# A change to a kernel

A Trainium2 kernel in raw Bass. Each change is traced through the code before it is run; then its result is given, and at the end why.

## The inputs

From the reference program:

~~~python
kernel_name = 'mk_xattn_ffn_d1_seqx_r2_80f759'
_drawn_inputs = setup_inputs
def setup_inputs(seed: int=0):
    np.random.seed(seed)
    _w = jnp.asarray
    def _rec_inputs():
        import jax
        import jax.numpy as jnp
        _rk = jax.random.key(seed)
        x = -0.000125 + 0.9999 * jax.random.normal(jax.random.fold_in(_rk, 1), (8, 100, 512), jnp.float32)
        _lenS = 100 - jax.random.randint(jax.random.fold_in(_rk, 7), (8,), 0, max(1, 100 // 4) + 1, jnp.int32)
        _lenS2 = 722 - jax.random.randint(jax.random.fold_in(_rk, 8), (8,), 0, max(1, 722 // 4) + 1, jnp.int32)
        _ctx_1024P = jax.random.normal(jax.random.fold_in(_rk, 11), (8, 16, 512), jnp.float32)
        _ctx_1024c = jax.random.dirichlet(jax.random.fold_in(_rk, 511), 0.3 * jnp.ones((16,), jnp.float32), (8, 722))
        _ctx_1024t = jnp.einsum('bsk,bkd->bsd', _ctx_1024c, _ctx_1024P)
        _ctx_1024t = _ctx_1024t * jax.lax.rsqrt(jnp.mean(jnp.square(_ctx_1024t)) + 1e-12) * 0.953939
        ctx_1024 = -1.78809e-06 + 0.0312453 * (_ctx_1024t + 0.3 * jax.random.normal(jax.random.fold_in(_rk, 611), (8, 722, 512), jnp.float32))
        return (x, ctx_1024)
    x, ctx_1024 = _rec_inputs()
    def _L0_xattn_setup():
        import jax, jax.numpy as jnp
        import numpy as np
        E, T, H, F = (16, 1024, 512, 2048)
        key = jax.random.key(seed)
        kx, k1, k2, k3 = jax.random.split(key, 4)
        s = 1.0 / np.sqrt(H)
        return {'x': jax.random.normal(kx, (E, T, H), dtype=jnp.float32), 'w1': jax.random.normal(k1, (E, F, H), dtype=jnp.float32) * s, 'v1': jax.random.normal(k2, (E, F, H), dtype=jnp.float32) * s, 'w2': jax.random.normal(k3, (E, F, H), dtype=jnp.float32) * s}
    _L0_xattn_all = _L0_xattn_setup()
    _L0_xattn_in = {k: v for k, v in _L0_xattn_all.items() if k in ()}
    del _L0_xattn_all
    def _L0_ffn_setup():
        import jax, jax.numpy as jnp
        import numpy as np
        B, S, D, F, E = (2, 1024, 512, 1024, 16)
        key = jax.random.key(seed)
        k = jax.random.split(key, 4)
        scale1 = float(np.sqrt(2.0 / D))
        scale2 = float(np.sqrt(2.0 / F))
        return {'h': jax.random.normal(k[0], (B, S, D), dtype=jnp.float32), 'router_w': jax.random.normal(k[1], (D, E), dtype=jnp.float32) * (1.0 / np.sqrt(D)), 'w1': jax.random.normal(k[2], (E, D, F), dtype=jnp.float32) * scale1, 'b1': jnp.zeros((E, F), dtype=jnp.float32), 'w2': jax.random.normal(k[3], (E, F, D), dtype=jnp.float32) * scale2, 'b2': jnp.zeros((E, D), dtype=jnp.float32)}
    _L0_ffn_all = _L0_ffn_setup()
    _L0_ffn_in = {k: v for k, v in _L0_ffn_all.items() if k in ('router_w', 'w1', 'b1', 'w2', 'b2')}
    del _L0_ffn_all
    return {'x': x, 'ctx_1024': ctx_1024, 'L0_ffn_router_w': _L0_ffn_in['router_w'], 'L0_ffn_w1': _L0_ffn_in['w1'], 'L0_ffn_b1': _L0_ffn_in['b1'], 'L0_ffn_w2': _L0_ffn_in['w2'], 'L0_ffn_b2': _L0_ffn_in['b2']}
def setup_inputs(seed=0):
    import zlib
    import numpy as np
    out = dict(_drawn_inputs(seed))
    spreads = {'L0_ffn_b1': (0.0, 0.416), 'L0_ffn_b2': (0.0, 0.407)}
    factors = {}
    for name, (base, spread) in spreads.items():
        noise = np.random.default_rng([zlib.crc32(name.encode()), seed]).standard_normal(out[name].shape)
        drawn = base * np.exp(spread * noise) if base else spread * noise
        out[name] = jnp.asarray(drawn.astype(out[name].dtype))
    for name, factor in factors.items():
        out[name] = (out[name] * factor).astype(out[name].dtype)
    return out
~~~

## The kernel

This version passes the check below. Parts that the changes do not touch are left out, as marked.

~~~python
# ... lines 1 to 4 stand in the diff
F32 = mybir.dt.float32
I32 = mybir.dt.int32
U32 = mybir.dt.uint32
ALU = mybir.AluOpType
ACT = mybir.ActivationFunctionType
AX = mybir.AxisListType
P = 128
NB, T, D, S = 8, 100, 512, 722
E, F = 16, 1024
TOK = NB * T
KD = D // P
KF = F // P
SC = -(-S // P)
CW = [min(P, S - P * c) for c in range(SC)]
# ... lines 19 to 27 stand in the diff
C_ID, C_ONE = 0, P
C_TRI = C_ONE + P
C_EM = C_TRI + T
# ... lines 31 to 55 left out
def build(nc, x, ctx_main, ctx_rest, router, w1, b1, w2, b2, consts, out):
    t_rows = nc.dram_tensor("t_rows", (TOK, D), F32).ap()
    xw_rows = nc.dram_tensor("xw_rows", (2 * TOK, XW), F32).ap()
    xw_by_token = xw_rows.rearrange("(n h) d -> n h d", h=2)
    out_halves = out.rearrange("b t (h d) -> (b t h) d", h=2)
    with ExitStack() as stack:
        def sb(name, shape, dt=F32):
            return stack.enter_context(nc.sbuf_tensor(name, shape, dt))
        def sem(name):
            return stack.enter_context(nc.semaphore(name))
        def sems(name, n):
            return [sem(f"{name}{i}") for i in range(n)]
        W1 = sb("W1", [P, SLOTS, KD, F])
        W2 = sb("W2", [P, SLOTS, KF, D])
# ... lines 70 to 83 stand in the diff
        bn_t, ag_t, ve_t, rs_t = sb("bn_t", [T, 6]), sb("ag_t", [T, 2]), sb("ve_t", [T, 1]), sb("rs_t", [T, 1])
        top, cand, who, gate = sb("top", [T, 1]), sb("cand", [T, E]), sb("who", [T, 1]), sb("gate", [T, 1])
        hot, hot_sum, hot_all = sb("hot", [T, E]), sb("hot_sum", [T, E]), sb("hot_all", [T, NB, E])
        rank_tmp, rank, over = sb("rank_tmp", [T, E]), sb("rank", [T, 1]), sb("over", [T, NTHR])
        quot, quot_all, rest = sb("quot", [T, 1]), sb("quot_all", [T, NB]), sb("rest", [T, 1])
        row_hot = sb("row_hot", [T, NB, BLK])
        cnt_over = ctxT[:, 0, 0:E * NTHR].rearrange("p (e n) -> p e n", e=E)
        before = ctxT[:, 1, 0:E * E].rearrange("p (e n) -> p e n", e=E)
        start_tok = ctxT[0:T, 2, 0:NB * E].rearrange("p (b e) -> p b e", b=NB)
        blk_hot = ctxT[0:T, 3, 0:NB * NCOL].rearrange("p (b n) -> p b n", b=NB)
# ... lines 94 to 113 stand in the diff
        thr = con[:, C_THR:C_THR + NTHR]
        rows64, blks = con[0:T, C_PM:C_PM + BLK], con[0:T, C_BLK:C_BLK + NCOL]
        tok_low = con[0:T, C_TOK:C_TOK + NB]
# ... lines 117 to 134 stand in the diff
            sem(n) for n in ("s_hid", "s_x2", "s_top", "s_cand", "s_who", "s_hot"))
        s_sum, s_rank, s_over, s_quot, s_rest, s_rowhot, s_gate = (
            sem(n) for n in ("s_sum", "s_rank", "s_over", "s_quot", "s_rest", "s_rowhot", "s_gate"))
        s_table, s_blkhot, s_ids, s_g0 = sem("s_table"), sem("s_blkhot"), sem("s_ids"), sem("s_g0")
        s_table2, s_yb_used, s_y_free = sem("s_table2"), sem("s_yb_used"), sem("s_y_free")
        s_apart_v, s_apart_p = sem("s_apart_v"), sem("s_apart_p")
        s_bps, s_hp, s_hTp, s_y = sem("s_bps"), sem("s_hp"), sem("s_hTp"), sem("s_y")
        s_w1_used, s_w2_used = sem("s_w1_used"), sem("s_w2_used")
# ... lines 143 to 231 stand in the diff
                last.then_inc(signal, 1)
            def logits(b):
                pe.wait_ge(s_tT, b + 1)
# ... lines 235 to 293 stand in the diff
            pe.wait_ge(s_blkhot, 1)
            for h in range(2):
                for b in range(NB):
# ... lines 297 to 309 stand in the diff
                    for h in range(2):
                        last = nc.tensor.matmul(p_y[BLK * h:BLK * h + BLK, 0:HD], hT[:, 2 * (c % 4) + c // 4, :],
# ... lines 312 to 321 stand in the diff
                    for h in range(2):
                        last = nc.tensor.matmul(p_h[BLK * h:BLK * h + BLK, :], blkT[:, k, :],
                                                W1[:, slot, k, D * h:D * h + D],
                                                start=(k == 0), stop=(k == KD - 1))
                last.then_inc(s_hp, 1)
                transpose_block(j + 1, s_w1_used if first else None)
                if before_slot is not None:
                    second_layer(j - 1, before_slot)
                pe.wait_ge(s_hc, j + 1)
                for c in range(4):
                    last = nc.tensor.transpose(p_hT[:, P * c:P * c + P], h_pre[:, P * c:P * c + P], ident)
                    if c == 0 and first and before_slot is not None:
# ... lines 334 to 342 stand in the diff
            second_layer(last, (E - 1) % SLOTS)
        @block.scalar
# ... lines 345 to 379 stand in the diff
            gate_tanh(NB - 1)
            def copy_block(j):
                act.wait_ge(s_bps, j + 1)
                nc.scalar.copy(blkT[:, :, :], p_blk[:, :].rearrange("p (k t) -> p k t", k=KD)[:, :, 0:BLK]).then_inc(s_blkT, 1)
# ... lines 384 to 391 left out
        def _(dve):
            def apart():
                dve.sem_inc(s_apart_v, 1)
            def norm(b, src, bn, ag, ve, rs, s_bn, s_ag, s_ve, s_rs, dst, signal):
                nc.vector.bn_stats(bn[:, :], src).then_inc(s_bn, 1)
                dve.wait_ge(s_bn, b + 1)
                apart()
                nc.vector.bn_aggr(ag[:, :], bn[:, :]).then_inc(s_ag, 1)
                dve.wait_ge(s_ag, b + 1)
# ... lines 401 to 409 stand in the diff
                dve.wait_ge(s_top, b + 1)
                nc.vector.scalar_tensor_tensor(out=cand[:, :], in0=p_lg[0:T, 0:E], scalar=top[:, 0:1], in1=e_low,
                                               op0=ALU.is_ge, op1=ALU.mult).then_inc(s_cand, 1)
                dve.wait_ge(s_cand, b + 1)
                nc.vector.tensor_reduce(who[:, :], cand[:, :], AX.X, ALU.min).then_inc(s_who, 1)
                dve.wait_ge(s_who, b + 1)
# ... lines 416 to 422 stand in the diff
                nc.vector.tensor_tensor(hot_sum[:, :], hot_sum[:, :], hot[:, :], ALU.add).then_inc(s_sum, 1)
                dve.wait_ge(s_rank, b + 1)
                nc.vector.tensor_scalar(over[:, :], thr[0:T], rank[:, 0:1], None, ALU.is_le).then_inc(s_over, 1)
                dve.wait_ge(s_over, b + 1)
                nc.vector.tensor_reduce(quot[:, :], over[:, :], AX.X, ALU.add).then_inc(s_quot, 1)
                dve.wait_ge(s_quot, b + 1)
                nc.vector.scalar_tensor_tensor(out=rest[:, :], in0=quot[:, :], scalar=-float(BLK), in1=rank[:, :],
                                               op0=ALU.mult, op1=ALU.add).then_inc(s_rest, 1)
                nc.vector.tensor_scalar(quot_all[:, bass.ds(b, 1)], quot[:, :], 1.0, None, ALU.mult)
                dve.wait_ge(s_rest, b + 1)
# ... lines 433 to 469 stand in the diff
            dve.wait_ge(s_table2, 1)
            nc.vector.tensor_reduce(extra[:, :], cnt_over, AX.X, ALU.add).then_inc(s_table2, 1)
# ... lines 472 to 475 left out
            nc.vector.tensor_reduce(start[:, :], before, AX.X, ALU.add).then_inc(s_table2, 1)
            dve.wait_ge(s_table2, 4)
            nc.vector.tensor_tensor(start[:, :], start[:, :], e_num, ALU.add).then_inc(s_table2, 1)
            dve.wait_ge(s_table2, 5)
            dve.wait_ge(s_rowhot, 2 * NB)
            nc.vector.tensor_tensor(start_tok, hot_all[:, :, :], start[0:T, :].unsqueeze(1).to_broadcast([T, NB, E]),
                                    ALU.mult).then_inc(s_table2, 1)
# ... lines 483 to 487 left out
            nc.vector.tensor_reduce(blk_of[:, :], start_tok, AX.X, ALU.add).then_inc(s_table2, 1)
            dve.wait_ge(s_table2, 7)
            nc.vector.tensor_tensor(blk_of[:, :], blk_of[:, :], quot_all[:, :], ALU.add).then_inc(s_table2, 1)
# ... lines 491 to 498 left out
            nc.vector.tensor_scalar(id_tok[:, :], p_rk[:, 0:NCOL], float(TOK), None, ALU.add).then_inc(s_ids, 1)
            nc.vector.tensor_scalar(id_half[:, :], p_rk[:, 0:NCOL], 2.0, halves, ALU.mult, ALU.add).then_inc(s_ids, 1)
# ... lines 501 to 522 stand in the diff
            last = blocks_of_experts(dve, unit)
            finish(last, (E - 1) % SLOTS)
        @block.gpsimd
        def _(pool):
            def apart():
                pool.sem_inc(s_apart_p, 1)
# ... lines 529 to 598 stand in the diff
    def laid(a, shape, order):
        return np.ascontiguousarray(np.transpose(np.reshape(np.asarray(a), shape), order))
# ... lines 601 to 620 left out
~~~

## The check

Each version is built for the chip and then run in the instruction-level simulator with its race detector on. The run must end, and the outputs must be finite and agree with the reference within bounds. A version can fail by a data race, a semaphore race, a deadlock, NaN or inf, wrong values, a read of memory that it has not written, or a refusal by the build. The simulator fills memory that was never written with NaN and refuses most reads of bytes that still belong to an earlier tile.

## Change 1, to the kernel above

~~~diff
--- before.py
+++ after.py
@@ -1,4 +1,5 @@
 from contextlib import ExitStack
+from itertools import chain
 import numpy as np
 import concourse.bass as bass
 from concourse import mybir
@@ -19,9 +20,10 @@
 SA = 3 * P
 BLK = 64
 MAXB = E - 1 + -(-(TOK - E + 1) // BLK)
-NCOL = MAXB + 1
+NCOL = MAXB + 2
 NTHR = TOK // BLK
-SLOTS = 4
+SLOTS = 3
+RING = 3
 HD = D // 2
 XW = HD + 1
 EPS = 1e-5
@@ -70,14 +72,14 @@
         con = sb("con", [P, C_ALL])
         rw = sb("rw", [P, KD, E])
         b1s = sb("b1s", [P, E, KF])
-        xin = sb("xin", [T, 2, D])
-        work = sb("work", [P, 2 * SC * D])
+        xin = sb("xin", [T, RING, D])
+        work = sb("work", [P, RING * SC * D])
         ctxT = sb("ctxT", [P, KD, S])
         xn = sb("xn", [T, D])
         xnT = sb("xnT", [P, KD, T])
         hid = sb("hid", [T, S])
         hidT = sb("hidT", [P, SC, T])
-        xw = sb("xw", [T, 2, 2, XW])
+        xw = sb("xw", [T, RING, 2, XW])
         tn = sb("tn", [T, D])
         tT = sb("tT", [P, KD, T])
         bn_x, ag_x, ve_x, rs_x = sb("bn_x", [T, 6]), sb("ag_x", [T, 2]), sb("ve_x", [T, 1]), sb("rs_x", [T, 1])
@@ -94,20 +96,22 @@
         extra, start, blk_of = sb("extra", [P, E]), sb("start", [P, E]), sb("blk_of", [T, NB])
         ends = sb("ends", [P, E + 1], I32)
         id_tok, id_half = sb("id_tok", [P, NCOL], U32), sb("id_half", [P, NCOL], U32)
-        at_t, at_x, at_out = sb("at_t", [P, 1], U32), sb("at_x", [P, 1], U32), sb("at_out", [P, 1], U32)
-        cxs = [work[:, SC * D * i:SC * D * (i + 1)].rearrange("p (c d) -> p c d", c=SC) for i in range(2)]
+        at_t, at_x, at_out = ([sb(f"{n}{i}", [P, 1], U32) for i in range(2)] for n in ("at_t", "at_x", "at_out"))
+        cxs = [work[:, SC * D * i:SC * D * (i + 1)].rearrange("p (c d) -> p c d", c=SC) for i in range(RING)]
         used = [0]
         def part2(n):
             used[0] += n
-            assert used[0] <= 2 * SC * D
+            assert used[0] <= RING * SC * D
             return work[:, used[0] - n:used[0]]
-        g_t = part2(D)
-        g_x = part2(XW)
+        g_t = [part2(D) for _ in range(2)]
+        g_x2 = part2(2 * XW)
+        g_x = [g_x2[:, XW * i:XW * i + XW] for i in range(2)]
         blkT = part2(KD * BLK).rearrange("p (k t) -> p k t", k=KD)
         h_pre = part2(D)
         hT = part2(KF * BLK).rearrange("p (c t) -> p c t", c=KF)
         y_b = part2(HD)
-        y_out = part2(HD)
+        y_out2 = part2(2 * HD)
+        y_out = [y_out2[:, HD * i:HD * i + HD] for i in range(2)]
         b2s = part2(SLOTS * HD).rearrange("p (s d) -> p s d", s=SLOTS)
         ident, ones = con[:, C_ID:C_ID + P], con[:, C_ONE:C_ONE + P]
         tri, e_low = con[0:T, C_TRI:C_TRI + T], con[0:T, C_EM:C_EM + E]
@@ -117,18 +121,20 @@
         e_before = con[:, C_LT:C_LT + E * E].rearrange("p (e n) -> p e n", e=E)
         e_num, halves, neg_half = con[:, C_E:C_E + E], con[:, C_HALF:C_HALF + 1], con[0:T, C_NH:C_NH + 1]
         bank = [stack.enter_context(nc.psum_tensor(f"bank{i}", [P, 512], F32)) for i in range(8)]
-        p_xa, p_xb, p_t, p_att, p_lg, p_rk = bank[0], bank[1], bank[2], bank[5], bank[6], bank[7]
-        p_c = bank[3:5]
+        p_xa, p_xb, p_t, p_att, p_lg = bank[0], bank[1], bank[2], bank[6], bank[7]
+        p_rk = p_lg[:, 64:128]
+        p_c = bank[3:6]
         p_h, p_hT, p_blk, p_y = bank[0], bank[1], bank[2], bank[5]
         s_con, s_out0 = sem("s_con"), sem("s_out0")
-        s_x, s_ctx = sems("s_x", 2), sems("s_ctx", 2)
+        s_x, s_ctx = sems("s_x_in", RING), sems("s_ctx", RING)
         s_w1, s_w2, s_b2 = sems("s_w1", SLOTS), sems("s_w2", SLOTS), sems("s_b2", SLOTS)
-        s_trow, s_xwrow = sem("s_trow"), sems("s_xwrow", 2)
+        s_trow, s_xwrow = sem("s_trow"), sems("s_xwrow", RING)
         s_x1ps, s_tps, s_cps, s_lgps = sem("s_x1ps"), sem("s_tps"), sem("s_cps"), sem("s_lgps")
         s_hps, s_xnps, s_att, s_rkps = sem("s_hps"), sem("s_xnps"), sem("s_att"), sem("s_rkps")
         s_cntps, s_idps = sem("s_cntps"), sem("s_idps")
-        s_gelu, s_tT, s_ctxT, s_hidT = sem("s_gelu"), sem("s_tT"), sem("s_ctxT"), sem("s_hidT")
+        s_gelu, s_tT, s_ctxA, s_hidT = sem("s_gelu"), sem("s_tT"), sem("s_ctxA"), sem("s_hidT")
         s_tanh, s_xnT = sem("s_tanh"), sem("s_xnT")
+        s_ctxD = sem("s_ctxD")
         s_bnx, s_agx, s_vex, s_rsx, s_xn = (sem(n) for n in ("s_bnx", "s_agx", "s_vex", "s_rsx", "s_xn"))
         s_bnt, s_agt, s_vet, s_rst, s_t = (sem(n) for n in ("s_bnt", "s_agt", "s_vet", "s_rst", "s_t"))
         s_hid, s_x2, s_top, s_cand, s_who, s_hot = (
@@ -143,89 +149,92 @@
         s_blkT, s_act = sem("s_blkT"), sem("s_act")
         s_hc, s_hb, s_yb, s_yo = sem("s_hc"), sem("s_hb"), sem("s_yb"), sem("s_yo")
         s_at_t, s_at_x, s_at_out = sem("s_at_t"), sem("s_at_x"), sem("s_at_out")
-        s_gt, s_gx, s_done = sem("s_gt"), sem("s_gx"), sem("s_done")
+        s_gt, s_gx, s_done = sems("s_gt", 2), sem("s_gx"), sem("s_done")
         block = stack.enter_context(nc.Block())
         def batches(eng, step):
-            step(0, 0, True, False)
-            with eng.Fori(0, (NB - 2) // 2) as i:
-                for u in range(2):
-                    step(2 * i + (1 + u), (1 + u) % 2, False, False)
-            step(NB - 1, (NB - 1) % 2, False, True)
+            step(0, 0, 0, True, False)
+            with eng.Fori(0, (NB - 2) // RING) as i:
+                for u in range(RING):
+                    step(RING * i + (1 + u), i + (1 + u) // RING, (1 + u) % RING, False, False)
+            step(NB - 1, (NB - 1) // RING, (NB - 1) % RING, False, True)
         def last_block(eng):
             return eng.value_load(ends[0:1, E:E + 1], min_val=E - 1, max_val=MAXB - 1)
         def blocks_of_experts(eng, unit):
-            def rest_of(e, slot, first, end):
+            def rest_of(e, rnd, slot, first, end):
                 with eng.If(end > first + 1):
                     with eng.Fori(first + 1, end) as j:
-                        unit(j, e, slot, slot, False)
-            def expert(e, slot):
+                        unit(j, e, rnd, slot, slot, False)
+            def expert(e, rnd, slot):
                 first = eng.value_load(ends[0:1, bass.ds(e - 1, 1)], min_val=1, max_val=MAXB - 1)
                 end = eng.value_load(ends[0:1, bass.ds(e, 1)], min_val=2, max_val=MAXB)
-                unit(first, e, slot, (slot - 1) % SLOTS, True)
-                rest_of(e, slot, first, end)
+                unit(first, e, rnd, slot, (slot - 1) % SLOTS, True)
+                rest_of(e, rnd, slot, first, end)
             end = eng.value_load(ends[0:1, 0:1], min_val=1, max_val=MAXB - E + 1)
-            unit(0, 0, 0, None, True)
-            rest_of(0, 0, 0, end)
+            unit(0, 0, 0, 0, None, True)
+            rest_of(0, 0, 0, 0, end)
             with eng.Fori(0, (E - 1) // SLOTS) as g:
                 for s in range(SLOTS):
-                    expert(SLOTS * g + (1 + s), (1 + s) % SLOTS)
-            for e in range(1 + SLOTS * ((E - 1) // SLOTS), E):
-                expert(e, e % SLOTS)
+                    expert(SLOTS * g + (1 + s), g + (1 + s) // SLOTS, (1 + s) % SLOTS)
+            assert (E - 1) % SLOTS == 0
             return last_block(eng)
         @block.sync
         def _(sp):
             def load_batch(b):
-                sp.dma_start(xin[:, b % 2, :], x[b]).then_inc(s_x[b % 2], 16)
-                sp.dma_start(cxs[b % 2][:, 0:SC - 1, :], ctx_main[b]).then_inc(s_ctx[b % 2], 16)
-                sp.dma_start(cxs[b % 2][0:CW[-1], SC - 1, :], ctx_rest[b]).then_inc(s_ctx[b % 2], 16)
+                r = b % RING
+                sp.dma_start(xin[:, r, :], x[b]).then_inc(s_x[r], 16)
+                sp.dma_start(cxs[r][:, 0:SC - 1, :], ctx_main[b]).then_inc(s_ctx[r], 16)
+                sp.dma_start(cxs[r][0:CW[-1], SC - 1, :], ctx_rest[b]).then_inc(s_ctx[r], 16)
+            def load_half(dst, src, signal):
+                n = dst.shape[1] // 2
+                for h in range(2):
+                    sp.dma_start(dst[:, n * h:n * h + n], src[:, n * h:n * h + n]).then_inc(signal, 16)
             load_batch(0)
             sp.dma_start(con[:, :], consts).then_inc(s_con, 16)
             sp.dma_start(rw[:, :, :], router).then_inc(s_con, 16)
             sp.dma_start(b1s[:, :, :], b1).then_inc(s_con, 16)
             load_batch(1)
+            load_batch(2)
             for b in range(NB):
-                if b % 2 == 0:
-                    sp.dma_start(W1[:, b // 2], w1[b // 2]).then_inc(s_w1[b // 2], 16)
-                else:
-                    sp.dma_start(W2[:, b // 2], w2[b // 2]).then_inc(s_w2[b // 2], 16)
-                if b + 2 < NB:
+                if b // 2 < SLOTS:
+                    W, w, signal = (W1, w1, s_w1) if b % 2 == 0 else (W2, w2, s_w2)
+                    load_half(W[:, b // 2], w[b // 2], signal[b // 2])
+                sp.wait_ge(s_t, b + 1)
+                sp.dma_start(t_rows[T * b:T * b + T, :], tn[:, :]).then_inc(s_trow, 16)
+                if b + RING < NB:
                     sp.wait_ge(s_att, b + 1)
                     sp.wait_ge(s_x2, b + 1)
-                    load_batch(b + 2)
-                sp.wait_ge(s_t, b + 1)
-                sp.dma_start(t_rows[T * b:T * b + T, :], tn[:, :]).then_inc(s_trow, 16)
+                    load_batch(b + RING)
                 sp.wait_ge(s_gate, b + 1)
-                sp.dma_start(xw_by_token[T * b:T * b + T], xw[:, b % 2]).then_inc(s_xwrow[b % 2], 16)
+                sp.dma_start(xw_by_token[T * b:T * b + T], xw[:, b % RING]).then_inc(s_xwrow[b % RING], 16)
             sp.wait_ge(s_att, NB)
             for s in range(SLOTS):
                 for h in range(2):
                     sp.dma_start(b2s[BLK * h:BLK * h + BLK, s], b2[s, h].partition_broadcast(BLK)
                                  ).then_inc(s_b2[s], 16)
+            def load_expert(e, rnd, s):
+                one = bass.ds(e, 1)
+                sp.wait_ge(s_w1_used, e - 1)
+                load_half(W1[:, s], w1[one].rearrange("o p k f -> (o p) k f"), s_w1[s])
+                sp.wait_ge(s_w2_used, e - 2)
+                load_half(W2[:, s], w2[one].rearrange("o p k f -> (o p) k f"), s_w2[s])
+                sp.wait_ge(s_yb_used, e - 2)
+                for h in range(2):
+                    sp.dma_start(b2s[BLK * h:BLK * h + BLK, s], b2[one, h].partition_broadcast(BLK)
+                                 ).then_inc(s_b2[s], 16)
             with sp.Fori(1, E // SLOTS) as g:
                 for s in range(SLOTS):
-                    e = SLOTS * g + s
-                    sp.wait_ge(s_w1_used, e - 2)
-                    sp.dma_start(W1[:, s], w1[bass.ds(e, 1)].rearrange("o p k f -> (o p) k f")
-                                 ).then_inc(s_w1[s], 16)
-                    sp.wait_ge(s_w2_used, e - 3)
-                    sp.dma_start(W2[:, s], w2[bass.ds(e, 1)].rearrange("o p k f -> (o p) k f")
-                                 ).then_inc(s_w2[s], 16)
-                    sp.wait_ge(s_yb_used, e - 3)
-                    for h in range(2):
-                        sp.dma_start(b2s[BLK * h:BLK * h + BLK, s],
-                                     b2[bass.ds(e, 1), h].partition_broadcast(BLK)
-                                     ).then_inc(s_b2[s], 16)
+                    load_expert(SLOTS * g + s, g, s)
+            load_expert(E - 1, E // SLOTS, 0)
         @block.tensor
         def _(pe):
-            def transpose_context(b, par, groups):
-                for c in groups:
-                    if not (isinstance(b, int) and b == 0 and c < 2):
-                        pe.wait_ge(s_ctxT, 6 * b + (c - 1))
-                    for k in range(KD):
-                        last = nc.tensor.transpose(p_c[c % 2][:, P * k:P * k + CW[c]],
-                                                   cxs[par][0:CW[c], c, P * k:P * k + P],
-                                                   ident[0:CW[c], 0:CW[c]])
-                    last.then_inc(s_cps, 1)
+            def context_transposes(place, c):
+                for k in range(KD):
+                    last = nc.tensor.transpose(p_c[c % 3][:, P * k:P * k + CW[c]],
+                                               cxs[place][0:CW[c], c, P * k:P * k + P],
+                                               ident[0:CW[c], 0:CW[c]])
+                    if k == KD - 1:
+                        last.then_inc(s_cps, 1)
+                    yield
             def transpose_rows(src, signal):
                 for k in range(KD):
                     last = nc.tensor.transpose(p_t[:, T * k:T * k + T], src[:, P * k:P * k + P], ident[0:T, 0:T])
@@ -235,59 +244,93 @@
                 for k in range(KD):
                     last = nc.tensor.matmul(p_lg[0:T, 0:E], tT[:, k, :], rw[:, k, :],
                                             start=(k == 0), stop=(k == KD - 1))
-                last.then_inc(s_lgps, 1)
+                    if k == KD - 1:
+                        last.then_inc(s_lgps, 1)
+                    yield
             def ranks(b):
                 pe.wait_ge(s_hot, b + 1)
                 pe.wait_ge(s_sum, b + 1)
                 nc.tensor.matmul(p_rk[0:T, 0:E], tri, hot[:, :], start=True, stop=False)
                 nc.tensor.matmul(p_rk[0:T, 0:E], ones[0:T, 0:T], hot_sum[:, :],
                                  start=False, stop=True).then_inc(s_rkps, 1)
-            def step(b, par, first, last_batch):
-                nxt = (par + 1) % 2
-                pe.wait_ge(s_ctxT, 6 * b + 6)
+                yield
+            def run(*work):
+                for w in work:
+                    for _ in w:
+                        pass
+            def step(b, rnd, place, first, last_batch):
+                nxt = (place + 1) % RING
+                pe.wait_ge(s_ctxD, b + 1)
+                pe.wait_ge(s_ctxA, 5 * b + 5)
                 pe.wait_ge(s_xnT, b + 1)
                 if not first:
                     pe.wait_ge(s_hidT, b)
-                for dst, lo, hi in ((p_xa, 0, SA), (p_xb, SA, S)):
+                if not last_batch:
+                    pe.wait_ge(s_ctx[nxt], 32 * (rnd + (place + 1) // RING) + 32)
+                    small = chain(*(context_transposes(nxt, c) for c in range(3)))
+                else:
+                    small = iter(())
+                for i, (dst, lo, hi) in enumerate(((p_xa, 0, SA), (p_xb, SA, S))):
                     for k in range(KD):
                         last = nc.tensor.matmul(dst[0:T, 0:hi - lo], xnT[:, k, :], ctxT[:, k, lo:hi],
                                                 start=(k == 0), stop=(k == KD - 1))
-                last.then_inc(s_x1ps, 1)
+                        if i == 1 and k == KD - 1:
+                            last.then_inc(s_x1ps, 1)
+                        next(small, None)
+                        if k % 2:
+                            next(small, None)
+                run(small)
                 if not first:
                     pe.wait_ge(s_t, b)
                     transpose_rows(tn, s_tps)
                 if not last_batch:
-                    pe.wait_ge(s_ctx[nxt], 16 * b + (48 - 16 * nxt))
-                    transpose_context(b + 1, nxt, range(0, SC // 2))
-                if not first:
-                    logits(b - 1)
+                    pe.wait_ge(s_ctxD, b + 2)
+                    run(context_transposes(nxt, 3))
                 pe.wait_ge(s_hid, b + 1)
                 for c in range(SC):
                     last = nc.tensor.transpose((p_xa if c < 3 else p_xb)[0:CW[c], T * (c % 3):T * (c % 3) + T],
                                                hid[:, P * c:P * c + CW[c]], ident[0:T, 0:T])
                 last.then_inc(s_hps, 1)
                 if not last_batch:
-                    transpose_context(b + 1, nxt, range(SC // 2, SC))
-                if not first:
-                    ranks(b - 1)
-                if not last_batch:
+                    pe.wait_ge(s_ctxA, 5 * b + 6)
+                    run(context_transposes(nxt, 4))
                     pe.wait_ge(s_xn, b + 2)
+                    if not first:
+                        pe.wait_ge(s_tT, b)
                     transpose_rows(xn, s_xnps)
                 pe.wait_ge(s_hidT, b + 1)
+                if not last_batch:
+                    pe.wait_ge(s_ctxA, 5 * b + 7)
+                early = [iter(()) if first else logits(b - 1), iter(()) if last_batch else context_transposes(nxt, 5)]
                 for c in range(SC):
-                    last = nc.tensor.matmul(p_att[0:T, :], hidT[0:CW[c], c, :], cxs[par][0:CW[c], c, :],
+                    last = nc.tensor.matmul(p_att[0:T, :], hidT[0:CW[c], c, :], cxs[place][0:CW[c], c, :],
                                             start=(c == 0), stop=(c == SC - 1))
-                last.then_inc(s_att, 1)
+                    if c == SC - 1:
+                        last.then_inc(s_att, 1)
+                    if c < 2:
+                        next(early[0], None)
+                        next(early[0], None)
+                    elif c < 4:
+                        next(early[1], None)
+                        next(early[1], None)
+                    elif c == 4 and not first:
+                        run(early[0], ranks(b - 1))
+                run(*early)
             pe.wait_ge(s_con, 48)
             pe.wait_ge(s_ctx[0], 32)
-            transpose_context(0, 0, range(SC))
+            for c in range(SC):
+                if c == 3:
+                    pe.wait_ge(s_ctxD, 1)
+                if c > 3:
+                    pe.wait_ge(s_ctxA, c - 3)
+                run(context_transposes(0, c))
             pe.wait_ge(s_xn, 1)
             transpose_rows(xn, s_xnps)
             batches(pe, step)
             pe.wait_ge(s_t, NB)
             transpose_rows(tn, s_tps)
-            logits(NB - 1)
-            ranks(NB - 1)
+            run(logits(NB - 1))
+            run(ranks(NB - 1))
             pe.wait_ge(s_sum, NB + 1)
             nc.tensor.matmul(p_lg[:, 0:E], ones[0:T, :], hot_sum[:, :], start=True, stop=True
                              ).then_inc(s_cntps, 1)
@@ -297,13 +340,22 @@
                     last = nc.tensor.matmul(p_rk[BLK * h:BLK * h + BLK, 0:NCOL], row_hot[:, b, :], blk_hot[:, b, :],
                                             start=(b == 0), stop=(b == NB - 1))
             last.then_inc(s_idps, 1)
-            def transpose_block(j, used_sem=None):
-                pe.wait_ge(s_gt, 16 * j + 16)
+            def transpose_from(j, par, used_sem):
+                buf = g_t[par]
+                pe.wait_ge(s_gt[par], 8 * j + (16 - 8 * par))
                 for k in range(KD):
-                    last = nc.tensor.transpose(p_blk[:, P * k:P * k + P], g_t[:, P * k:P * k + P], ident)
+                    last = nc.tensor.transpose(p_blk[:, P * k:P * k + P], buf[:, P * k:P * k + P], ident)
                     if k == 0 and used_sem is not None:
                         last.then_inc(used_sem, 1)
                 last.then_inc(s_bps, 1)
+            def transpose_block(j, used_sem=None):
+                if isinstance(j, int):
+                    transpose_from(j, j % 2, used_sem)
+                else:
+                    with pe.If(pe.snap(j % 2) > 0):
+                        transpose_from(j, 1, used_sem)
+                    with pe.Else():
+                        transpose_from(j, 0, used_sem)
             def second_layer(j, slot):
                 pe.wait_ge(s_act, j + 1)
                 for c in range(KF):
@@ -312,10 +364,10 @@
                                                 W2[:, slot, c, HD * h:HD * h + HD],
                                                 start=(c == 0), stop=(c == KF - 1))
                 last.then_inc(s_y, 1)
-            def unit(j, e, slot, before_slot, first):
+            def unit(j, e, rnd, slot, before_slot, first):
                 pe.wait_ge(s_blkT, j + 1)
                 if first:
-                    pe.wait_ge(s_w1[slot], loads(e, slot))
+                    pe.wait_ge(s_w1[slot], 32 * rnd + 32)
                 if before_slot is not None:
                     pe.wait_ge(s_hc, j)
                 for k in range(KD):
@@ -334,9 +386,7 @@
                         last.then_inc(s_w2_used, 1)
                 last.then_inc(s_hTp, 1)
                 if first:
-                    pe.wait_ge(s_w2[slot], loads(e, slot))
-            def loads(e, slot):
-                return 4 * e + (16 - 4 * slot)
+                    pe.wait_ge(s_w2[slot], 32 * rnd + 32)
             pe.wait_ge(s_table, 1)
             transpose_block(0)
             last = blocks_of_experts(pe, unit)
@@ -345,35 +395,37 @@
         def _(act):
             def copy_context(b, groups):
                 for c in groups:
-                    act.wait_ge(s_cps, 6 * b + (c + 1))
+                    act.wait_ge(s_cps, SC * b + (c + 1))
                     nc.scalar.copy(ctxT[:, :, P * c:P * c + CW[c]],
-                                   p_c[c % 2][:, :].rearrange("p (k f) -> p k f", k=KD)[:, :, 0:CW[c]]
-                                   ).then_inc(s_ctxT, 1)
+                                   p_c[c % 3][:, :].rearrange("p (k f) -> p k f", k=KD)[:, :, 0:CW[c]]
+                                   ).then_inc(s_ctxA, 1)
             def copy_rows(dst, wait, signal, b):
                 act.wait_ge(wait, b + 1)
                 nc.scalar.copy(dst[:, :, :], p_t[:, 0:KD * T].rearrange("p (k t) -> p k t", k=KD)).then_inc(signal, 1)
             def gate_tanh(b):
                 act.wait_ge(s_top, b + 1)
                 nc.scalar.activation(gate[:, :], top[:, :], ACT.Tanh, scale=0.5).then_inc(s_tanh, 1)
-            def step(b, par, first, last_batch):
+            def step(b, rnd, place, first, last_batch):
                 act.wait_ge(s_x1ps, b + 1)
-                nc.scalar.activation(hid[:, 0:SA], p_xa[0:T, 0:SA], ACT.Gelu_apprx_tanh)
+                nc.scalar.activation(hid[:, 0:SA], p_xa[0:T, 0:SA], ACT.Gelu_apprx_tanh).then_inc(s_gelu, 1)
                 nc.scalar.activation(hid[:, SA:S], p_xb[0:T, 0:S - SA], ACT.Gelu_apprx_tanh).then_inc(s_gelu, 1)
+                if not last_batch:
+                    copy_context(b + 1, (1, 2))
                 if not first:
                     copy_rows(tT, s_tps, s_tT, b - 1)
                 if not last_batch:
-                    copy_context(b + 1, range(0, SC // 2))
+                    copy_context(b + 1, (3,))
                 act.wait_ge(s_hps, b + 1)
                 nc.scalar.copy(hidT[:, 0:3, :], p_xa[:, 0:3 * T].rearrange("p (c t) -> p c t", c=3))
                 nc.scalar.copy(hidT[:, 3:5, :], p_xb[:, 0:2 * T].rearrange("p (c t) -> p c t", c=2))
                 nc.scalar.copy(hidT[0:CW[5], 5, :], p_xb[0:CW[5], 2 * T:3 * T]).then_inc(s_hidT, 1)
                 if not last_batch:
-                    copy_context(b + 1, range(SC // 2, SC))
+                    copy_context(b + 1, (4,))
+                    copy_rows(xnT, s_xnps, s_xnT, b + 1)
+                    copy_context(b + 1, (5,))
                 if not first:
                     gate_tanh(b - 1)
-                if not last_batch:
-                    copy_rows(xnT, s_xnps, s_xnT, b + 1)
-            copy_context(0, range(SC))
+            copy_context(0, range(1, SC))
             copy_rows(xnT, s_xnps, s_xnT, 0)
             batches(act, step)
             copy_rows(tT, s_tps, s_tT, NB - 1)
@@ -401,9 +453,9 @@
                 nc.vector.tensor_scalar(ve[:, :], ag[:, 1:2], EPS, None, ALU.add).then_inc(s_ve, 1)
                 dve.wait_ge(s_rs, b + 1)
                 nc.vector.tensor_scalar(dst, src, ag[:, 0:1], rs[:, 0:1], ALU.subtract, ALU.mult).then_inc(signal, 1)
-            def norm_x(b, par, loads):
-                dve.wait_ge(s_x[par], loads)
-                norm(b, xin[:, par, :], bn_x, ag_x, ve_x, rs_x, s_bnx, s_agx, s_vex, s_rsx, xn[:, :], s_xn)
+            def norm_x(b, rnd, place):
+                dve.wait_ge(s_x[place], 16 * rnd + 16)
+                norm(b, xin[:, place, :], bn_x, ag_x, ve_x, rs_x, s_bnx, s_agx, s_vex, s_rsx, xn[:, :], s_xn)
             def route(b):
                 dve.wait_ge(s_lgps, b + 1)
                 nc.vector.tensor_reduce(top[:, :], p_lg[0:T, 0:E], AX.X, ALU.max).then_inc(s_top, 1)
@@ -416,7 +468,7 @@
                 nc.vector.tensor_scalar(hot[:, :], e_low, who[:, 0:1], None, ALU.is_equal).then_inc(s_hot, 1)
                 here = hot_all[:, bass.ds(b, 1), :].rearrange("p o e -> p (o e)")
                 nc.vector.tensor_scalar(here, e_low, who[:, 0:1], None, ALU.is_equal).then_inc(s_rowhot, 1)
-            def place(b, par):
+            def rank_and_gate(b, place):
                 dve.wait_ge(s_rkps, b + 1)
                 nc.vector.tensor_tensor_reduce(rank_tmp[:, :], p_rk[0:T, 0:E], hot[:, :], 1.0, 0.0,
                                                ALU.mult, ALU.add, rank[:, :]).then_inc(s_rank, 1)
@@ -433,37 +485,42 @@
                 here = row_hot[:, bass.ds(b, 1), :].rearrange("p o n -> p (o n)")
                 nc.vector.tensor_scalar(here, rows64, rest[:, 0:1], None, ALU.is_equal).then_inc(s_rowhot, 1)
                 dve.wait_ge(s_tanh, b + 1)
-                nc.vector.tensor_scalar(xw[:, par, 0, HD:XW], gate[:, :], 0.5, 0.5, ALU.mult, ALU.add)
-                nc.vector.tensor_scalar(xw[:, par, 1, HD:XW], gate[:, :], 0.5, 0.5, ALU.mult, ALU.add
+                nc.vector.tensor_scalar(xw[:, place, 0, HD:XW], gate[:, :], 0.5, 0.5, ALU.mult, ALU.add)
+                nc.vector.tensor_scalar(xw[:, place, 1, HD:XW], gate[:, :], 0.5, 0.5, ALU.mult, ALU.add
                                         ).then_inc(s_gate, 1)
-            def step(b, par, first, last_batch):
-                nxt = (par + 1) % 2
-                dve.wait_ge(s_gelu, b + 1)
+            def copy_context(b):
+                dve.wait_ge(s_cps, SC * b + 1)
+                nc.vector.tensor_copy(ctxT[:, :, 0:P], p_c[0][:, :].rearrange("p (k f) -> p k f", k=KD)
+                                      ).then_inc(s_ctxD, 1)
+            def step(b, rnd, place, first, last_batch):
+                if not last_batch:
+                    dve.wait_ge(s_xnps, b + 1)
+                    norm_x(b + 1, rnd + (place + 1) // RING, (place + 1) % RING)
+                    dve.wait_ge(s_x1ps, b + 1)
+                    copy_context(b + 1)
+                dve.wait_ge(s_gelu, 2 * b + 1)
                 nc.vector.tensor_tensor(hid[:, 0:SA], hid[:, 0:SA], p_xa[0:T, 0:SA], ALU.mult)
+                dve.wait_ge(s_gelu, 2 * b + 2)
                 nc.vector.tensor_tensor(hid[:, SA:S], hid[:, SA:S], p_xb[0:T, 0:S - SA], ALU.mult).then_inc(s_hid, 1)
                 if not first:
                     route(b - 1)
-                if not last_batch:
-                    norm_x(b + 1, nxt, pair_loads(b + 1, nxt))
-                if not first:
-                    place(b - 1, nxt)
+                    rank_and_gate(b - 1, (place - 1) % RING)
                 dve.wait_ge(s_att, b + 1)
-                dve.wait_ge(s_xwrow[par], pair_loads(b, par))
-                x2 = xw[:, par, :, 0:HD]
-                nc.vector.tensor_tensor(x2, xin[:, par, :].rearrange("p (h d) -> p h d", h=2),
+                dve.wait_ge(s_xwrow[place], 16 * rnd + 16)
+                x2 = xw[:, place, :, 0:HD]
+                nc.vector.tensor_tensor(x2, xin[:, place, :].rearrange("p (h d) -> p h d", h=2),
                                         p_att[0:T, :].rearrange("p (h d) -> p h d", h=2), ALU.add).then_inc(s_x2, 1)
                 dve.wait_ge(s_x2, b + 1)
                 dve.wait_ge(s_trow, 16 * b + 16)
                 norm(b, x2, bn_t, ag_t, ve_t, rs_t, s_bnt, s_agt, s_vet, s_rst,
                      tn[:, :].rearrange("p (h d) -> p h d", h=2), s_t)
-            def pair_loads(b, par):
-                return 8 * b + (16 - 8 * par)
             nc.vector.memset(hot_sum[:, :], 0.0).then_inc(s_sum, 1)
             dve.wait_ge(s_con, 48)
-            norm_x(0, 0, 16)
+            norm_x(0, 0, 0)
+            copy_context(0)
             batches(dve, step)
             route(NB - 1)
-            place(NB - 1, (NB - 1) % 2)
+            rank_and_gate(NB - 1, (NB - 1) % RING)
             dve.wait_ge(s_cntps, 1)
             nc.vector.tensor_tensor(cnt_over, p_lg[:, 0:E].unsqueeze(2).to_broadcast([P, E, NTHR]),
                                     thr.unsqueeze(1).to_broadcast([P, E, NTHR]), ALU.is_gt).then_inc(s_table2, 1)
@@ -501,22 +558,26 @@
             def finish(j, slot):
                 dve.wait_ge(s_y, j + 1)
                 nc.vector.tensor_tensor(y_b, p_y[:, 0:HD], b2s[:, slot], ALU.add).then_inc(s_yb, 1)
-                dve.wait_ge(s_yb, j + 1)
+                odd = dve.snap(j % 2) if not isinstance(j, int) else j % 2
+                xg = g_x2[:, bass.ds(odd * XW, HD)]
+                gates = g_x2[:, bass.ds(odd * XW + HD, 1)]
+                yo = y_out2[:, bass.ds(odd * HD, HD)]
                 dve.wait_ge(s_gx, 16 * j + 16)
                 dve.wait_ge(s_y_free, j + 1)
-                nc.vector.scalar_tensor_tensor(out=y_out, in0=y_b, scalar=g_x[:, HD:XW], in1=g_x[:, 0:HD],
+                dve.wait_ge(s_yb, j + 1)
+                nc.vector.scalar_tensor_tensor(out=yo, in0=y_b, scalar=gates, in1=xg,
                                                op0=ALU.mult, op1=ALU.add).then_inc(s_yo, 1)
-            def unit(j, e, slot, before_slot, first):
+            def unit(j, e, rnd, slot, before_slot, first):
                 dve.wait_ge(s_hp, j + 1)
                 nc.vector.tensor_copy(h_pre, p_h[:, :]).then_inc(s_hc, 1)
                 if before_slot is not None:
                     finish(j - 1, before_slot)
                     if first:
                         dve.sem_inc(s_yb_used, 1)
+                bias = b1s[:, bass.ds(e, 1), :].rearrange("p o c -> p (o c)").unsqueeze(2).to_broadcast([P, KF, BLK])
                 if first:
-                    dve.wait_ge(s_b2[slot], 8 * e + (32 - 8 * slot))
+                    dve.wait_ge(s_b2[slot], 32 * rnd + 32)
                 dve.wait_ge(s_hTp, j + 1)
-                bias = b1s[:, bass.ds(e, 1), :].rearrange("p o c -> p (o c)").unsqueeze(2).to_broadcast([P, KF, BLK])
                 nc.vector.tensor_tensor(hT[:, :, :], p_hT[:, :].rearrange("p (c t) -> p c t", c=KF), bias, ALU.add
                                         ).then_inc(s_hb, 1)
             dve.wait_ge(s_table, 1)
@@ -529,70 +590,90 @@
             def inverse_root(b, ve, rs, s_ve, s_rs):
                 pool.wait_ge(s_ve, b + 1)
                 nc.gpsimd.tensor_tensor(rs[:, :], ve[:, :], neg_half, ALU.pow).then_inc(s_rs, 1)
-            def step(b, par, first, last_batch):
+            def step(b, rnd, place, first, last_batch):
                 if not last_batch:
                     inverse_root(b + 1, ve_x, rs_x, s_vex, s_rsx)
                 inverse_root(b, ve_t, rs_t, s_vet, s_rst)
             pool.sem_inc(s_trow, 16)
-            pool.sem_inc(s_xwrow[0], 16)
-            pool.sem_inc(s_xwrow[1], 16)
+            for r in range(RING):
+                pool.sem_inc(s_xwrow[r], 16)
             bound_t, bound_x = pool.to_reg(TOK - 1), pool.to_reg(2 * TOK - 1)
             pool.wait_ge(s_con, 48)
             inverse_root(0, ve_x, rs_x, s_vex, s_rsx)
             batches(pool, step)
-            def gather_t(j, column):
-                nc.gpsimd.tensor_copy(at_t[:, :], id_tok[:, column]).then_inc(s_at_t, 1)
+            def column(j):
+                return slice(j, j + 1) if isinstance(j, int) else bass.ds(j, 1)
+            def gather_t(j, par):
+                nc.gpsimd.tensor_copy(at_t[par][:, :], id_tok[:, column(j)]).then_inc(s_at_t, 1)
                 pool.wait_ge(s_at_t, j + 1)
                 apart()
-                nc.gpsimd.indirect_dma_start(g_t[0:BLK], None, t_rows, bass.IndirectOffsetOnAxis(ap=at_t[0:BLK, :], axis=0),
-                                             bounds_check=bound_t, oob_is_err=False).then_inc(s_gt, 16)
-            def gather_x(j, column):
-                nc.gpsimd.tensor_copy(at_x[:, :], id_half[:, column]).then_inc(s_at_x, 1)
+                nc.gpsimd.indirect_dma_start(g_t[par][0:BLK], None, t_rows,
+                                             bass.IndirectOffsetOnAxis(ap=at_t[par][0:BLK, :], axis=0),
+                                             bounds_check=bound_t, oob_is_err=False).then_inc(s_gt[par], 16)
+            def gather_x(j, par):
+                nc.gpsimd.tensor_copy(at_x[par][:, :], id_half[:, column(j)]).then_inc(s_at_x, 1)
                 pool.wait_ge(s_at_x, j + 1)
                 apart()
-                nc.gpsimd.indirect_dma_start(g_x, None, xw_rows, bass.IndirectOffsetOnAxis(ap=at_x[:, :], axis=0),
+                nc.gpsimd.indirect_dma_start(g_x[par], None, xw_rows,
+                                             bass.IndirectOffsetOnAxis(ap=at_x[par][:, :], axis=0),
                                              bounds_check=bound_x, oob_is_err=False).then_inc(s_gx, 16)
-            def scatter(j, column):
-                nc.gpsimd.tensor_copy(at_out[:, :], id_half[:, column]).then_inc(s_at_out, 1)
+            def scatter(j, par):
+                nc.gpsimd.tensor_copy(at_out[par][:, :], id_half[:, column(j)]).then_inc(s_at_out, 1)
                 pool.wait_ge(s_at_out, j + 1)
                 pool.wait_ge(s_yo, j + 1)
                 apart()
-                nc.gpsimd.indirect_dma_start(out_halves, bass.IndirectOffsetOnAxis(ap=at_out[:, :], axis=0), y_out,
-                                             None, bounds_check=bound_x, oob_is_err=False).then_inc(s_done, 16)
+                nc.gpsimd.indirect_dma_start(out_halves, bass.IndirectOffsetOnAxis(ap=at_out[par][:, :], axis=0),
+                                             y_out[par], None, bounds_check=bound_x, oob_is_err=False
+                                             ).then_inc(s_done, 16)
             pool.wait_ge(s_idps, 1)
-            nc.gpsimd.memset(g_t, 0.0).then_inc(s_g0, 1)
-            nc.gpsimd.memset(g_x, 0.0).then_inc(s_g0, 1)
+            for g in (*g_t, g_x2):
+                nc.gpsimd.memset(g, 0.0).then_inc(s_g0, 1)
             pool.wait_ge(s_trow, 16 * NB + 16)
-            for p in range(2):
-                pool.wait_ge(s_xwrow[p], 8 * NB + 16)
             pool.wait_ge(s_ids, 2)
-            pool.wait_ge(s_g0, 2)
+            pool.wait_ge(s_g0, 3)
+            gather_t(0, 0)
+            gather_t(1, 1)
+            for r in range(RING):
+                pool.wait_ge(s_xwrow[r], 16 * (1 + len(range(r, NB, RING))))
+            gather_x(0, 0)
             last = last_block(pool)
-            gather_t(0, slice(0, 1))
-            gather_x(0, slice(0, 1))
-            pool.wait_ge(s_gt, 16)
-            pool.wait_ge(s_bps, 1)
-            gather_t(1, slice(1, 2))
-            pool.sem_inc(s_y_free, 1)
-            def step2(j):
+            def block_step(j, par, scatters=True):
                 pool.wait_ge(s_bps, j + 1)
                 apart()
-                gather_t(j + 1, bass.ds(j + 1, 1))
-                if not isinstance(j, int):
-                    pool.wait_ge(s_done, 16 * (j - 1))
-                pool.sem_inc(s_y_free, 1)
-                scatter(j - 1, slice(0, 1) if isinstance(j, int) else bass.ds(j - 1, 1))
-                pool.wait_ge(s_gx, 16 * j)
+                gather_t(j + 2, par)
+                if scatters:
+                    if not isinstance(j, int):
+                        pool.wait_ge(s_done, 16 * (j - 1))
+                    pool.sem_inc(s_y_free, 1)
+                    scatter(j - 1, 1 - par)
+                pool.wait_ge(s_gx, 16 * j + 16)
                 apart()
-                gather_x(j, bass.ds(j, 1))
-            step2(1)
+                gather_x(j + 1, 1 - par)
+            pool.sem_inc(s_y_free, 1)
+            block_step(0, 0, scatters=False)
+            block_step(1, 1)
             with pool.Fori(2, last + 1) as j:
-                step2(j)
+                with pool.If(pool.snap(j % 2) > 0):
+                    block_step(j, 1)
+                with pool.Else():
+                    block_step(j, 0)
             pool.wait_ge(s_done, 16 * last)
-            pool.sem_inc(s_y_free, 1)
-            scatter(last, bass.ds(last, 1))
+            apart()
+            with pool.If(pool.snap(last % 2) > 0):
+                scatter(last, 1)
+            with pool.Else():
+                scatter(last, 0)
             pool.wait_ge(s_done, 16 * last + 16)
-            pool.wait_ge(s_gt, 16 * last + 32)
+            apart()
+            with pool.If(pool.snap(last % 2) > 0):
+                for par in range(2):
+                    pool.wait_ge(s_gt[par], 8 * last + 24)
+                pool.sem_inc(s_apart_p, 1)
+            with pool.Else():
+                pool.wait_ge(s_gt[0], 8 * last + 32)
+                pool.wait_ge(s_gt[1], 8 * last + 16)
+                pool.sem_inc(s_apart_p, 1)
+            pool.wait_ge(s_gx, 16 * last + 32)
 def kernel(x, ctx_1024, L0_ffn_router_w, L0_ffn_w1, L0_ffn_b1, L0_ffn_w2, L0_ffn_b2):
     import concourse.bacc as bacc
     from concourse.bass_utils import run_bass_kernel_spmd
~~~

### Trace

1. Hunks in order.
   - Import of `chain`. `NCOL = MAXB + 2`, `SLOTS = 3`, `RING = 3`.
   - `xin`, `work` and `xw` get three places.
   - `at_*`, `g_t`, `g_x` and `y_out` are doubled. `p_c` takes banks 3 to 5, `p_att` bank 6, `p_lg` bank 7, and `p_rk` is columns 64:128 of bank 7.
   - `s_ctxT` splits into `s_ctxA` and `s_ctxD`. `s_x`, `s_ctx`, `s_xwrow` and `s_gt` are resized.
   - `batches` and the expert loops carry `rnd`. Sync loads weights in halves.
   - PE interleaves small work through generators and picks `g_t` by parity.
   - ACT copies context chunks 1 to 5 and DVE copies chunk 0. `norm_x` moves to the front of the DVE step.
   - `finish` indexes by parity. Pool prefetches two token blocks and one x block.

2. Loop arithmetic. `Fori(0, 6 // 3)` gives i = 0, 1, so b = 1..6. At u=2, b = 3i+3, `rnd` = i+1, place 0. The last step is b=7, rnd 2, place 1. For experts, `Fori(0, 5)` covers e = 1..15 and `(E - 1) % SLOTS` is 0. Sync g = 1..4 covers e = 3..14, then `load_expert(E - 1, 5, 0)`. All agree with b//3, b%3, e//3 and e%3.

3. Names and space. `sems("s_x", 3)` would have made an `s_x2` beside the existing one, but the base is now `s_x_in`. W1+W2 shrink by 32 KiB per partition. `work` grows 12288 bytes, and `xin` and `xw` about 4 KiB together, so the total falls. `part2` sums to 1024+514+256+512+512+256+512+768 = 4354, under 9216.

4. Is a `p_c` bank rewritten before its copy? Chunks 0 to 2 of b+1 go into banks 3, 4, 5 after `s_ctxA >= 5 * b + 5`, which means chunks 3 to 5 of b are copied. Chunk 3 (bank 3) waits `s_ctxD, b + 2`. Chunk 4 waits 5b+6, chunk 1 copied. Chunk 5 waits 5b+7, chunk 2 copied. In the prologue c=4 waits 1 and c=5 waits 2. Counts are exact.

5. Is `ctxT` overwritten while x1 of b reads it? The DVE copy follows `dve.wait_ge(s_x1ps, b + 1)`, and the ACT copies follow the same wait. The next x1 waits both context semaphores. `s_cps` still rises 6 per batch: x1 draws 1+2+1+2 generator steps per half, 12 in all, which is three chunks of four.

6. Bank 7 is now shared. The Trainium skill's PSUM page says a `first_mm` clears the bits of the bank's written quadrants. Could logits break a rank group? The four logits matmuls are drawn at c=0 and c=1, and `ranks` runs whole at c=4, with its two matmuls adjacent. Could PE write bank 7 during a DVE read? `ranks` waits `s_hot`, which follows the `top` and `cand` reads. `logits(b - 1)` waits `s_tT` b, which descends from `s_t` b, issued after the earlier `rank_and_gate`. The count matmul waits `s_sum` NB+1, raised by the `hot_sum` add behind the rank reduce on the FIFO DVE. `att` in bank 6 has its own group. Nothing overlaps.

7. `p_t` and `p_xa`. `transpose_rows(tn)` follows `s_xnT, b + 1`, and `transpose_rows(xn)` of b+1 waits `s_tT, b`. DVE multiplies `p_xa` after `s_gelu` 2b+1 while ACT may still read `p_xb`, another bank. PE overwrites them after `s_hid`. `p_att` is rewritten after `s_t, b`, which follows x2 of b-1.

8. Could the first phase stall? In step 1, x1 needs batch 2's context, loaded up front. DVE's `norm_x(2)` needs `s_xnps` 2, sent in step 0. `s_ctxD` 3 then lets PE emit chunk 3, hid follows, ACT copies chunks 3, hidT, 4, xnT and 5, and PE gives chunk 5 before `ranks`, so `gate_tanh` is reached. Sync sends t_rows 0 before waiting `s_gate` 1, so DVE's `s_trow` wait in step 1 is met. Batch 3 is loaded after `s_att` 1 and `s_x2` 1. The last step draws nothing from its empty iterators.

9. Row stores. DVE waits `s_xwrow[place]` at 16·rnd+16: the initial 16 plus one per earlier store. Pool's final targets are 64, 64 and 48, matching three, three and two stores.

10. Weights. Two halves give 32 per expert, and PE waits 32·rnd+32. Is a slot freed early? Expert e reuses the slot of e-3. The first unit of e-2 makes `s_w1_used` e-1, exactly the wait. `s_w2_used` and `s_yb_used` reach e-2 there, also the waits. `b2s` overlaps the context area only after `s_att` NB.

11. Token gathers. PE waits 8j+16-8·par: 16, 16, 32, 32 for j=0..3. `block_step(j)` refills the same buffer after `s_bps` j+1, which also proves the offsets in `at_t[par]` were consumed. The highest column is last+2 ≤ MAXB+1 = NCOL-1; `p_rk` has 64 columns for 30. `blk_hot` takes 240 of 722. The constant builder is left out, so the content of the extra column is not printed.

12. x gathers. `gather_x(j + 1)` fills the buffer block j-1 used, and scatter(j-1) has waited `s_yo` j. The `s_gx` wait of 16j+16 precedes the next issue, so one semaphore never has two in flight. The final 16·last+32 matches last+2 gathers.

13. Output. `s_y_free` reaches j+1 in `block_step(j)` after `s_done` 16(j-1), so scatters 0..j-2 have landed. `finish(j)` writes the half scatter(j-2) read. For j=2 that is scatter 0, done. j=0 and 1 use fresh halves. scatter(last) waits `s_yo` last+1, whose credit came in `block_step(last)`. The tail `s_gt` targets are 8last+24 each for odd last, and 8last+32 and 8last+16 for even, equal to the issued counts.

14. Could the second phase lock? PE's `transpose_block(j + 1)` needs `block_step(j - 1)`, which waits `s_bps` j. The step before it waits only for finish(j-3), done in unit(j-2). No circle. Both branches of the `If` raise `used_sem` and `s_bps` once.

15. Operands. `g_x2[:, bass.ds(odd * XW + HD, 1)]` is a [P,1] pointer scalar at a register offset, in SBUF and fp32-aligned, with odd in 0..1. The Trainium skill does not say that a register-held scalar start is refused. All operands start at partition 0.

16. No printed line yields a fault. The riskiest access is bank 7 shared by logits and ranks, closed by `s_hot` and by `s_tT` through `s_t`. What remains is the builder's view of dynamic scalars and of `j % 2`. The forecast is a pass.

Verdict before the run: it passes the check (chance of passing: 81 in 100).

### Result

The version passed the check.

## Why change 1 passed

A near version failed with a data race:

~~~text
RaceCondition: Single-core race (core 0)
WRITE(xn) without proper synchronization with prior op READ(xn) which is PE instruction #25, but this WRITE is only synchronized with PE instructions through #4.
Prior Instruction I-281 :  PE Matmult wait:S[s_xn]>=1 out=[dt.float32@bank2_set:[[512, 128], [1, 100]]] in=[dt.float32@con_set:[[760, 100], [1, 100]], dt.float32@xn_set:[[512, 100], [1, 128]]] start_tensor_calc=True stop_tensor_calc=True is_transpose=True tile_size=(128, 128) tile_position=(0, 0) 
[cut]
~~~

From that version to this one (the hunks that bear on the fault; 8 others are left out):

~~~diff
--- before.py
+++ after.py
@@ -493,4 +495,5 @@
             def step(b, rnd, place, first, last_batch):
                 if not last_batch:
+                    dve.wait_ge(s_xnps, b + 1)
                     norm_x(b + 1, rnd + (place + 1) // RING, (place + 1) % RING)
                     dve.wait_ge(s_x1ps, b + 1)
~~~

The easiest place to break is `xn`, which is single-buffered although `xin` and `work` now have three places. This change moves `norm_x(b + 1)` to the front of the DVE step, ahead of the `s_gelu` waits. Its last operation rewrites `xn` while `transpose_rows(xn, s_xnps)` for batch b may still be reading it. `dve.wait_ge(s_xnps, b + 1)` orders the two, because that count rises on the last of the four transposes.

The near version lacked that wait. Its message fits exactly. The PE prologue issues 6 × 4 = 24 context transposes, so #25 is the first `xn` transpose, the one waiting `s_xn` ≥ 1. Before `norm_x(1)`, the only PE signal DVE had taken was `s_cps` ≥ 1 in `copy_context(0)`, which covers transposes 1 to 4: "only synchronized with PE instructions through #4". In the older order `dve.wait_ge(s_gelu, b + 1)` came before `norm_x`. GELU follows x1, x1 waits `s_xnT`, and that copy waits `s_xnps`, so the old position implied the order.

The rule, from the message and consistent with the Trainium skill's overview on independent engines: a write needs a wait that covers the other engine's last read. The near version's other differences were not isolated by a run.

On a chip. No chip run of this version is shown, and a pass in the simulator leaves that open.

The trace in hindsight. The forecast was right, but no step asked whether `xn` is overwritten while PE reads it. Step 8 quotes "DVE's `norm_x(2)` needs `s_xnps` 2" only as a possible stall, and step 16 names bank 7 as the riskiest access. The pass was reached with the main risk unexamined.

Step 14, "waits only for finish(j-3)": `block_step(j - 2)` also waits `s_bps` j-1, `s_done` 16(j-3) for j-2 ≥ 2, and `s_gx` 16(j-1). Step 15, "All operands start at partition 0": the rewritten `b2s[BLK * h:BLK * h + BLK, s]` destination starts at partition 64 for h = 1.

The pass settles, for the simulator, the doubts on dynamic scalars, on `j % 2` and on the extra column from the left-out constant builder.

To carry over. When a producer is moved earlier in an engine's step and its destination stays single-buffered, check which wait it formerly stood behind and whether a new wait covers the other engine's last read.
